# A change to a kernel

A Trainium2 kernel in raw Bass. Each change is traced through the code before it is run; then its result is given, and at the end why.

## The inputs

From the reference program:

~~~python
kernel_name = 'mk_adaln_ffn_d2_seqx_r4_4a1fcb'
~~~

The reference program's inputs, by name, type and shape:

~~~text
x: float32 [16, 256, 256]
itok_B_0_2: int32 [16]
itok_B_0_30: int32 [16]
L0_cond_W1: float32 [256, 64]
L0_cond_b1: float32 [64]
L0_cond_v: float32 [64]
L0_ffn_wg: float32 [32, 256]
L0_ffn_w1: float32 [32, 256, 256]
L0_ffn_w2: float32 [32, 256, 256]
L0_ffn_w3: float32 [32, 256, 256]
L0_ffn_sw1: float32 [256, 256]
L0_ffn_sw2: float32 [256, 256]
L0_ffn_sw3: float32 [256, 256]
L1_cond_W: float32 [32, 256, 256]
L1_cond_b: float32 [32, 256]
L1_ffn_ln1_g: float32 [256]
L1_ffn_ln1_b: float32 [256]
L1_ffn_Wqkv: float32 [256, 768]
L1_ffn_Wproj: float32 [256, 256]
L1_ffn_ln2_g: float32 [256]
L1_ffn_ln2_b: float32 [256]
L1_ffn_Wgate: float32 [256, 8]
L1_ffn_W1: float32 [8, 256, 1024]
L1_ffn_b1: float32 [8, 1024]
L1_ffn_W2: float32 [8, 1024, 256]
L1_ffn_b2: float32 [8, 256]
~~~

## The kernel

This version passes the check below. Parts that the changes do not touch are left out, as marked.

~~~python
from contextlib import ExitStack
import numpy as np
import concourse.bass as bass
from concourse import mybir
F32 = mybir.dt.float32
BF16 = mybir.dt.bfloat16
F32R = mybir.dt.float32r
I32 = mybir.dt.int32
U32 = mybir.dt.uint32
ALU = mybir.AluOpType
ACT = mybir.ActivationFunctionType
AX = mybir.AxisListType
P = 128
B, T, D = 16, 256, 256
N = B * T
NT = N // P
TB = T // P
DC = D // P
A0 = 64
E0, K0, G0, KG0 = 32, 4, 8, 4
CAP0 = int(1.25 * N * K0 / E0)
S0 = E0 * CAP0
# ... lines 23 to 26 left out
H, HD = 16, 16
HP = 32
HG = P // HP
NG = H // HG
EPS = 1e-5
NEG = -1e30
class Mark:
    def __init__(self, sem, value):
        self.sem, self.value = sem, value
class Queue:
    def __init__(self, new_sem, name):
        self.new_sem, self.name = new_sem, name
        self.steps, self.seen, self.last = [], {}, None
    def stage(self, what):
        self.sem, self.count = self.new_sem(f"{self.name}_{what}"), 0
    def wait(self, *marks):
        for m in marks:
            if m is not None and self.seen.get(id(m.sem), 0) < m.value:
                self.seen[id(m.sem)] = m.value
                self.steps.append(lambda e, m=m: e.wait_ge(m.sem, m.value))
    def run(self, fn, *marks):
        self.wait(*marks)
        self.steps.append(fn)
    def mark(self, fn, *marks):
        self.wait(*marks)
        self.count += 1
        self.last = Mark(self.sem, self.count)
        self.steps.append(lambda e, s=self.sem: fn(e).then_inc(s, 1))
        return self.last
    def chain(self, fn, *marks):
        return self.mark(fn, self.last, *marks)
    def play(self, engine):
        for step in self.steps:
            step(engine)
class Lane:
    def __init__(self, sem):
        self.sem, self.count = sem, 0
    def dma(self, queue, fn, *marks):
        queue.wait(*marks)
        self.count += 16
        queue.steps.append(lambda e: fn(e).then_inc(self.sem, 16))
        return Mark(self.sem, self.count)
def wide(ap, axis, shape):
    return ap.unsqueeze(axis).broadcast_to(shape)
def shape_constants():
    p = np.arange(P)
    ident = np.eye(P, dtype=np.float32)
    before = (p[:, None] < p[None, :]).astype(np.float32)
# ... lines 75 to 87 left out
    small = np.concatenate([
        np.tile(np.arange(G0), (P, 1)), np.tile(np.arange(E0), (P, 1)),
        np.tile(np.arange(E0) * CAP0 - S0, (P, 1)), np.tile(np.arange(E1) * CAP1 - S1, (P, 1)),
# ... lines 91 to 98 left out
def bass_adaln_ffn(nc, io, out, debug=None):
    ctx = ExitStack()
    with ctx:
        return _build(nc, ctx, io, out, debug)
def _build(nc, ctx, io, out, debug):
    def sem(name):
        return ctx.enter_context(nc.semaphore(name))
    def lanes(name, n):
        return [Lane(sem(f"{name}{i}")) for i in range(n)]
    def sb(name, shape, dt=F32, scope=ctx):
        return scope.enter_context(nc.sbuf_tensor(name, shape, dt))
    pe, act, dve, pool, sp = (Queue(sem, n) for n in ("pe", "act", "dve", "pool", "sp"))
    engines = [pe, act, dve, pool]
    def stage(name):
        for q in engines:
            q.stage(name)
    def meet(*queues):
        ends = [q.last for q in queues]
        for q in queues:
            q.wait(*ends)
    stage("pool0")
    PS = ctx.enter_context(nc.psum_tensor("banks", [P, 8, 512], F32))
    pooled = nc.dram_tensor("pooled", (N, D), F32, kind="Internal").ap()
    table0 = nc.dram_tensor("table0", (S0, 1), U32, kind="Internal").ap()
    done0 = nc.dram_tensor("done0", (S0 + 1, D), F32, kind="Internal").ap()
    normed = nc.dram_tensor("normed", (N + 1, D), F32, kind="Internal").ap()
    table1 = nc.dram_tensor("table1", (S1, 2), F32, kind="Internal").ap()
    X = sb("X", [P, NT, D])
    BIG = sb("BIG", [P, DC * N])
    XFT = BIG[:, :].rearrange("p (c n) -> p c n", c=DC)
    ident = sb("ident", [P, P])
    before = sb("before", [P, P])
# ... lines 131 to 136 left out
    heads = small[:, G0 + 2 * E0 + E1 + DC:]
    w_pick0 = sb("w_pick0", [P, NT, K0])
    slot0 = sb("slot0", [P, NT, K0], U32)
    pair1 = sb("pair1", [P, NT, K1, 2])
    w_pick1 = pair1[:, :, :, 1]
# ... lines 142 to 154 left out
    def load_x(q, w):
        x_ready[q] = x_in[q].dma(sp, lambda e: e.dma_start(
            X[:, q * 8:q * 8 + w, :], x_v[:, q * 8:q * 8 + w, :]))
# ... lines 158 to 186 left out
    NXF = 4
    xf_out = lanes("xf_out", NXF)
    XF = sb("XF", [P, NXF, TB, D], scope=s)
# ... lines 190 to 224 left out
    M = {}
    def transposes(bank, src, waits):
        for c in range(DC):
            for t in range(TB):
                fn = lambda e, c=c, t=t: e.transpose(PS[:, bank, c * T + t * P:c * T + (t + 1) * P],
                                                     src(t)[:, c * P:(c + 1) * P], ident[:, :])
                if c == DC - 1 and t == TB - 1:
                    return pe.mark(fn, *waits)
                pe.run(fn, *waits)
    def bank2(bank, n=T):
        return PS[:, bank, :].rearrange("p (a n) -> p a n", n=n)
    def p_transpose(b):
        m = transposes(0, lambda t: X[:, TB * b + t, :], [c_base, x_ready[b // 4], M.get(("xT", b - 1))])
        M["xT", b] = act.mark(lambda e: e.activation(xT[:, b % 2, :, :], bank2(0), ACT.Copy), m, M.get(("hid", b - 2)))
    def p_hidden(b):
        for c in range(DC):
            fn = lambda e, c=c: e.matmul(PS[0:A0, 1, 0:T], w1c[:, c, :], xT[:, b % 2, c, :], start=(c == 0), stop=(c == DC - 1))
            if c < DC - 1:
                pe.run(fn, M["xT", b], M.get(("aT", b - 1)), c_cond)
        M["hid", b] = m = pe.mark(fn)
        M["aT", b] = act.mark(lambda e: e.activation(aT[:, b % 2, :], PS[0:A0, 1, 0:T], ACT.Tanh, bias=b1c[:, 0:1]),
                              m, c_cond, M.get(("sc", b - 2)))
    def p_mask(b):
        i = b % 2
        dve.mark(lambda e: e.scalar_tensor_tensor(mask[:, i, :, :], poolc[:, 1, :, :], kind[:, 0, b:b + 1],
                                                  poolc[:, 0, :, :], ALU.mult, ALU.add), M.get(("msc", b - 2)))
        M["mask", b] = dve.chain(lambda e: e.scalar_tensor_tensor(mask[:, i, :, :], poolc[:, 2, :, :], kind[:, 1, b:b + 1],
                                                                  mask[:, i, :, :], ALU.mult, ALU.add))
    def p_scores(b):
        i = b % 2
        M["sc", b] = m = pe.mark(lambda e: e.matmul(PS[:, 2, 0:T], vb[:, :], aT[:, i, :], start=True, stop=True),
                                 M["aT", b], m_vb, M.get(("msc", b - 1)))
        M["msc", b] = dve.mark(lambda e: e.tensor_tensor(msc[:, i, :, :], mask[:, i, :, :], wide(PS[:, 2, 0:T], 1, [P, TB, T]),
                                                         ALU.add), m, M["mask", b], M.get(("exp", b - 2)))
        m = dve.chain(lambda e: e.tensor_reduce(nmax[:, i, :], msc[:, i, :, :], AX.X, ALU.max, negate=True))
        for c in range(TB):
            m2 = act.mark(lambda e, c=c: e.activation(pr[:, i, c, :], msc[:, i, c, :], ACT.Exp, bias=nmax[:, i, c:c + 1],
                                                      accum_out=psum_[:, i, c:c + 1]), m, M.get(("prT_pe", b - 2)),
                          M.get(("pinv", b - 2)))
        M["exp", b] = m2
# ... lines 265 to 293 left out
    def p_turn_back(b):
        m = transposes(5, lambda t: XF[:, b % NXF, t, :], [M["XF", b], M.get(("XFT", b - 1))])
        M["XFT_pe", b] = m
        M["XFT", b] = act.mark(lambda e: e.activation(XFT[:, :, b * T:(b + 1) * T], bank2(5), ACT.Copy), m)
    R = 4
    class Router:
# ... lines 300 to 315 left out
        def choose(self, g, logits, m_logits):
# ... lines 317 to 324 left out
            if self.groups:
                G = self.groups
# ... lines 327 to 339 left out
                SG = [P, R, G, E // G]
# ... lines 341 to 364 left out
        def rank(self, g, bank):
# ... lines 366 to 381 left out
            M["slot" + self.tag, g] = dve.chain(lambda e: e.tensor_scalar(
                self.slots[:, t0:t0 + R, :], self.sf[:, :, :], float(self.cap * E), None, ALU.add))
    router0 = Router(region, "0", E0, K0, G0, CAP0, base0, w_pick0, slot0)
    GB = R // TB
    scat0 = Lane(sem("scat0"))
# ... lines 387 to 399 left out
    def p_dispatch(b):
        if b % GB != GB - 1:
            return
        g = b // GB
        router0.rank(g, 7)
        for bb in range(b - GB + 1, b + 1):
            for t in range(TB):
                for k in range(K0):
                    M["scat0"] = scat0.dma(pool, lambda e, bb=bb, t=t, k=k: e.indirect_dma_start(
                        table0, bass.IndirectOffsetOnAxis(ap=slot0[:, TB * bb + t, k:k + 1], axis=0),
                        token[:, TB * bb + t:TB * bb + t + 1].bitcast(U32), None, bounds_check=S0 - 1, oob_is_err=False),
                        M["slot0", g], filled0, c_base)
# ... lines 412 to 429 left out
    NXE = 3
    CH = 512
    NCH = N // CH
# ... lines 433 to 442 left out
    def split(hi, lo, x, hi_marks, lo_marks=()):
        m_hi = act.mark(lambda e: e.activation(hi, x, ACT.Copy), *hi_marks)
        m_lo = dve.mark(lambda e: e.tensor_tensor(lo, x, hi.bitcast(F32), ALU.subtract), m_hi, *lo_marks)
        return m_hi, m_lo
    def product(o, a, b, start, stop, marked, *waits):
        for k, (i, j) in enumerate(((0, 0), (0, 1), (1, 0))):
            fn = lambda e, k=k, i=i, j=j: e.matmul(o, a[i], b[j], start=start and k == 0, stop=stop and k == 2,
                                                   skip_group_check=True)
            if marked and k == 2:
                return pe.mark(fn)
            pe.run(fn, *waits)
    parts = [(0, k) for k in range(NCH)] + [(n + 1, 0) for n in range(E0)]
    NPT = len(parts)
    W0, U, Dn = {}, {}, {}
    def load_w0(j):
        names = ("L0_ffn_sw1", "L0_ffn_sw3", "L0_ffn_sw2") if j == 0 else ("L0_ffn_w1", "L0_ffn_w3", "L0_ffn_w2")
        for i, name in enumerate(names):
            src = io[name] if j == 0 else io[name][j - 1]
            W0[j] = w_in[j % NW0].dma(sp, lambda e, i=i, src=src: e.dma_start(
                w0[:, j % NW0, i, :].rearrange("p (c f) -> p c f", c=DC), src.rearrange("(c p) f -> p c f", p=P)),
                *[M.get(("w_split", j - NW0, q)) for q in range(3)])
    def split_w(j, i):
        if j > E0:
            return
        flat = lambda t: t[:, j % 2, i, :, :].rearrange("p c f -> p (c f)")
        free = Dn.get(j - 2) if i == 2 else U.get(j - 2)
        _, M["w_split", j, i] = split(flat(hi_w), flat(lo_w), w0[:, j % NW0, i, :], [W0[j], free])
# ... lines 470 to 473 left out
    XE, O = {}, {}
    def load_xe(n):
        for i in range(NS0):
            XE[n] = xe_in[n % NXE].dma(pool, lambda e, i=i: e.indirect_dma_start(
                xe[:, n % NXE, i, :], None, pooled, bass.IndirectOffsetOnAxis(ap=idx0[:, n, i:i + 1], axis=0)),
                m_idx0, *all_stored, M.get(("turned", n - NXE)))
    TURN, OUT = 4, 6
    t_free, o_free, free_h, hidden_free = [None] * 2, [None] * 2, [None] * 2, [None] * 2
    def tokens_x(k):
        i = k % 2
        for c in range(DC):
            _, M["x", k, c] = split(
                hi_x[:, i, c * CH:(c + 1) * CH], lo_x[:, i, c * CH:(c + 1) * CH], XFT[:, c, k * CH:(k + 1) * CH],
                [M.get(("up", k - 2))])
# ... lines 488 to 506 left out
    def up_unit(pt, hc, q, w):
# ... lines 508 to 522 left out
        def finish():
            dst = (slice(None), pt % 2, hc, slice(q * w, (q + 1) * w))
            _, M["h", pt, hc, q] = split(hi_h[dst], lo_h[dst], hidden[:, i, 0:w],
                                                            [m2, M.get(("down", pt - 2))])
            hidden_free[i] = M["h", pt, hc, q]
        flush()
        waiting.append(finish)
        M["up", pt] = U[j] = m
    def flush():
        while waiting:
            waiting.pop(0)()
    def down_pair(pt, u):
        j = parts[pt][0]
        n_tiles = (CH if j == 0 else CAP0) // P
        tiles = range(2 * u, min(2 * u + 2, n_tiles))
        if not tiles:
            return
        bank = OUT + u % 2
        ready = [M.get(("h", pt, hc, q)) for hc in range(2) for q in range(2)]
        for i in tiles:
            for hc in range(2):
                m = product(PS[:, bank, (i % 2) * D:(i % 2 + 1) * D], [t[:, pt % 2, hc, i * P:(i + 1) * P] for t in (hi_h, lo_h)],
                            [t[:, j % 2, 2, hc, :] for t in (hi_w, lo_w)], hc == 0, hc == 1, i == tiles[-1] and hc == 1,
                            *ready, M["w_split", j, 2], o_free[u % 2])
        w = len(tiles)
        if j == 0:
            tt = parts[pt][1] * n_tiles + 2 * u
            o_free[u % 2] = dve.mark(lambda e: e.tensor_tensor(X[:, tt:tt + 2, :], X[:, tt:tt + 2, :], bank2(bank), ALU.add), m)
        else:
            n = j - 1
            o_free[u % 2] = M["res", n, u] = dve.mark(lambda e: e.tensor_copy(
                res[:, n % 2, 2 * u:2 * u + w, :], PS[:, bank, 0:w * D].rearrange("p (a n) -> p a n", n=D)), m, O.get(n - 2))
        M["down", pt] = Dn[j] = m
    def store_res(n):
        O[n] = res_out[n % 2].dma(sp, lambda e: e.dma_start(
            done0[n * CAP0:(n + 1) * CAP0, :].rearrange("(p s) d -> p s d", p=P), res[:, n % 2, :, :]),
            *[M["res", n, u] for u in range(3)])
    for i in range(3):
        split_w(0, i)
    load_w0(NW0)
    tokens_x(0)
    for n in range(2):
        load_xe(n)
    for pt in range(NPT + 1):
        if pt < NPT:
            j, k = parts[pt]
            if j:
                for h in range(4):
                    up_unit(pt, h // 2, h % 2, CAP0 // 2)
                    if h < 2:
                        split_w(j + 1, h)
                if j + 1 < E0:
                    load_xe(j + 1)
            else:
                for h in range(2):
                    up_unit(pt, h, 0, CH)
                    if k == NCH - 1:
                        split_w(1, h)
        flush_now = pt >= NPT - 1
        if flush_now:
            flush()
        nxt = pt + 1
        turning = nxt < NPT and parts[nxt][0] > 0
        if turning:
            turn_xe(parts[nxt][0] - 1, range(2))
        elif nxt < NPT:
            tokens_x(nxt)
        if pt > 0:
            down_pair(pt - 1, 0)
        if turning:
            turn_xe(parts[nxt][0] - 1, range(2, 3))
        if pt > 0:
            down_pair(pt - 1, 1)
            down_pair(pt - 1, 2)
            if parts[pt - 1][0]:
                store_res(parts[pt - 1][0] - 1)
        if pt < NPT and (j or k == NCH - 1):
            split_w(j + 1, 2)
            if j + 1 + NW0 <= E0:
                load_w0(j + 1 + NW0)
    all_done0 = [O[E0 - 2], O[E0 - 1]]
    layer0.close()
    stage("attn")
    meet(pe, act, dve, pool)
    region = ExitStack()
    ctx.enter_context(region)
    s = region
    ends = (pe.last, act.last, dve.last, pool.last)
    for q in (sp, pool, act, dve):
        q.wait(*ends, *all_done0)
    NGA = 2
    G0b = sb("G0b", [P, NGA, TB, K0, D], scope=s)
    WS = sb("WS", [P, 2, DC, D], scope=s)
    BS = sb("BS", [P, 2, D], scope=s)
    wqkv = sb("wqkv", [P, DC, 3 * D], scope=s)
    wproj = sb("wproj", [P, DC, D], scope=s)
    wgate = sb("wgate", [P, DC, E1], scope=s)
    lng = sb("lng", [P, 4, DC], scope=s)
    ropec = sb("ropec", [P, TB, 2, 2, HD // 2], scope=s)
    causal_f = sb("causal_f", [P, P], scope=s)
    causal = sb("causal", [P, HG, P], BF16, scope=s)
    ident_b = sb("ident_b", [P, P], BF16, scope=s)
    x1T = sb("x1T", [P, DC, T], scope=s)
    XC = sb("XC", [P, 3, TB, D], scope=s)
    st = sb("st", [P, 2, TB, 6], scope=s)
    mv = sb("mv", [P, 2, TB, 2], scope=s)
    ve = sb("ve", [P, 2, TB], scope=s)
    rs = sb("rs", [P, 2, TB], scope=s)
    xn = sb("xn", [P, TB, D], scope=s)
    hT1 = sb("hT1", [P, DC, T], scope=s)
    NP_ = 4
    QK = sb("QK", [P, TB, 2, H, NP_, HD], F32R, s)
    VP = sb("VP", [P, 2, TB, H, HP], scope=s)
    rm = sb("rm", [P, 2, 2, 2, H, HD], scope=s)
    HQ = P // (NP_ * HD)
    qT = sb("qT", [P, NG, HG // HQ, T], F32R, s)
    kT = sb("kT", [P, NG, HG // HQ, T], F32R, s)
    NPN = 2
    smax = sb("smax", [P, NPN, 2 * HG], scope=s)
    PN = sb("PN", [P, NPN, 3, 512], scope=s)
    PT = sb("PT", [P, NPN, 3, 512], scope=s)
    oT = sb("oT", [P, 2, NG, T], scope=s)
    rsum = sb("rsum", [P, TB, H], scope=s)
    at = sb("at", [P, TB, H, HD], scope=s)
    atT = sb("atT", [P, DC, T], scope=s)
    XR = sb("XR", [P, 2, TB, D], scope=s)
    NXN = 2
    XN2 = sb("XN2", [P, NXN, TB, D], scope=s)
    h2T = atT
    lgs = sb("lgs", [P, R * E1], scope=s)
    router1 = Router(region, "1", E1, K1, 0, CAP1, base1, w_pick1, slot1)
    gat0 = lanes("gat0_", NGA)
    ws_in = lanes("ws_in", 2)
    scat1 = Lane(sem("scat1"))
    xn_out = lanes("xn_out", NXN)
    base_out = Lane(sem("base_out"))
    attn_in = Lane(sem("attn_in"))
    out_v = out.rearrange("b (c p) d -> p (b c) d", p=P)
    for dst, src in ((causal_f[:, :], io["c_causal"]),
                     (wqkv[:, :, :], io["L1_ffn_WqkvT"].rearrange("(c p) f -> p c f", p=P)),
                     (wproj[:, :, :], io["L1_ffn_Wproj"].rearrange("(c p) f -> p c f", p=P)),
                     (wgate[:, :, :], io["L1_ffn_Wgate"].rearrange("(c p) f -> p c f", p=P)),
                     (lng[:, :, :], io["ln_cols"]), (ropec[:, :, :, :, :], io["c_rope"])):
        c_attn = attn_in.dma(sp, lambda e, d=dst, s_=src: e.dma_start(d, s_))
    W_all = io["L1_cond_W"].rearrange("c i o -> (c i) o")
    w1e_in = lanes("w1e_in", 2)
    W1E = {}
    def load_w1e(n, *marks):
        v = BIG[:, (n % 2) * N:(n % 2 + 1) * N]
        w1e_in[n % 2].dma(sp, lambda e: e.dma_start(v[:, 0:DC * F1].rearrange("p (c f) -> p c f", c=DC),
                                                    io["L1_ffn_W1"][n].rearrange("(c p) f -> p c f", p=P)), *marks)
        W1E[n] = w1e_in[n % 2].dma(sp, lambda e: e.dma_start(v[:, DC * F1:].rearrange("p (c f) -> p c f", f=D),
                                                             io["L1_ffn_W2"][n].rearrange("(c p) f -> p c f", p=P)))
    load_w1e(0)
    load_w1e(1)
    errands = []
    def run_errands(n):
        for _ in range(min(n, len(errands))):
            errands.pop(0)()
    def gather(b):
        def result(t, k):
            M["g0", b] = gat0[b % NGA].dma(pool, lambda e: e.indirect_dma_start(
                G0b[:, b % NGA, t, k, :], None, done0,
                bass.IndirectOffsetOnAxis(ap=slot0[:, TB * b + t, k:k + 1], axis=0)), M.get(("comb", b - NGA)), fill_end)
        def matrix(c):
            ws_in[b % 2].dma(pool, lambda e: e.indirect_dma_start(
                WS[:, b % 2, c, :], None, W_all, bass.IndirectOffsetOnAxis(ap=cat_row[:, b, c:c + 1], axis=0)),
                M.get(("xc_pe", b - 2)))
        def bias():
            M["ws", b] = ws_in[b % 2].dma(pool, lambda e: e.indirect_dma_start(
                BS[:, b % 2, :], None, io["L1_cond_b"], bass.IndirectOffsetOnAxis(ap=cat_id[:, b:b + 1], axis=0)),
                M.get(("xc", b - 2)))
        for t in range(TB):
            for k in range(K0):
                errands.append(lambda t=t, k=k: result(t, k))
        for c in range(DC):
            errands.append(lambda c=c: matrix(c))
        errands.append(bias)
    gather(0)
    run_errands(8)
    m_vp0 = pool.mark(lambda e: e.memset(VP[:, :, :, :, :], 0.0))
    m_vp0 = pool.mark(lambda e: e.memset(VP[:, :, :, :, HD:HD + 1], 1.0), m_vp0)
    run_errands(99)
    gather(1)
    run_errands(99)
    for j in range(HG):
        dve.mark(lambda e, j=j: e.tensor_copy(causal[:, j, :], causal_f[:, :]), c_attn)
    m_causal = dve.mark(lambda e: e.tensor_copy(ident_b[:, :], ident[:, :]))
    TBANK, OBANK, LBANK = 3, 5, 6
    light_free = [None, None]
    lcount = [0]
    def light():
        i = lcount[0] % 2
        lcount[0] += 1
        return i, LBANK + i, light_free[i]
    def combine(b, half=None):
        for t in range(TB) if half is None else (half,):
            tt = TB * b + t
            for k in range(K0):
                M["comb", b] = dve.chain(lambda e, t=t, k=k, tt=tt: e.scalar_tensor_tensor(
                    X[:, tt, :], G0b[:, b % NGA, t, k, :], w_pick0[:, tt, k:k + 1], X[:, tt, :], ALU.mult, ALU.add),
                    M["g0", b])
    def a_turn(b):
        i, bank, free = light()
        m = transposes(bank, lambda t: X[:, TB * b + t, :], [M["comb", b], free])
        light_free[i] = M["x1T", b] = act.mark(lambda e: e.activation(x1T[:, :, :], bank2(bank), ACT.Copy),
                                               m, M.get(("xc_pe", b - 1)))
    def tokens_by(bank, src, w, waits):
        for t in range(TB):
            for c in range(DC):
                fn = lambda e, t=t, c=c: e.matmul(PS[:, bank, t * D:(t + 1) * D], src[:, c, t * P:(t + 1) * P], w(c),
                                                  start=(c == 0), stop=(c == DC - 1))
                if t == TB - 1 and c == DC - 1:
                    return pe.mark(fn)
                pe.run(fn, *waits)
    pending = [[], []]
    def run_pending():
        pending.append([])
        for f in pending.pop(0):
            f()
    def norm(src, j, dst, dst_free, then):
        for t in range(TB):
            dve.mark(lambda e, t=t: e.bn_stats(st[:, j, t, :], src[:, t, :]), dve.last)
        for t in range(TB):
            dve.chain(lambda e, t=t: e.bn_aggr(mv[:, j, t, :], st[:, j, t, :]))
        m = dve.chain(lambda e: e.tensor_scalar(ve[:, j, :], mv[:, j, :, 1], EPS, None, ALU.add))
        m = pool.mark(lambda e: e.tensor_tensor(rs[:, j, :], ve[:, j, :], nhalf[:, :], ALU.pow), m, m_nhalf)
        def scale():
            for t in range(TB):
                m2 = dve.mark(lambda e, t=t: e.tensor_scalar(dst[:, t, :], src[:, t, :], mv[:, j, t, 0:1], rs[:, j, t:t + 1],
                                                             ALU.subtract, ALU.mult), m, *dst_free)
            then(m2)
        pending[-1].append(scale)
    def a_matrix(b):
        i, bank, free = light()
        M["xc_pe", b] = m = tokens_by(bank, x1T, lambda c: WS[:, b % 2, c, :], [M["x1T", b], M["ws", b], free])
        light_free[i] = M["xc", b] = dve.mark(lambda e: e.tensor_tensor(
            XC[:, b % 3, :, :], bank2(bank), wide(BS[:, b % 2, :], 1, [P, TB, D]), ALU.add), m, M.get(("xr", b - 3)))
        norm(XC[:, b % 3, :, :], 0, xn, [M.get(("xn_pe", b - 1))], lambda m: M.update({("xn", b): m}))
    def affine_turn(src, waits, j, dst, dst_free):
        i, bank, free = light()
        m = transposes(bank, src, [*waits, free])
        for c in range(DC):
            light_free[i] = act.mark(lambda e, c=c: e.activation(
                dst[:, c, :], PS[:, bank, c * T:(c + 1) * T], ACT.Identity,
                bias=lng[:, j + 1, c:c + 1], scale=lng[:, j, c:c + 1]), m, dst_free, c_attn)
        return m, light_free[i]
    def a_norm_turn(b):
        M["xn_pe", b], M["hT1", b] = affine_turn(lambda t: xn[:, t, :], [M["xn", b]], 0, hT1, M.get(("v_pe", b - 1)))
    def a_qk(b, t):
        i, bank, free = light()
        for c in range(DC):
            fn = lambda e, c=c: e.matmul(PS[:, bank, :], hT1[:, c, t * P:(t + 1) * P], wqkv[:, c, 0:2 * D],
                                         start=(c == 0), stop=(c == DC - 1))
            if c < DC - 1:
                pe.run(fn, M["hT1", b], free, c_attn)
        m = pe.mark(fn)
        halves = "p q (h a f) -> p q (h a) f"
        src = PS[:, bank, :].rearrange("p (q h f) -> p q h f", q=2, f=HD // 2)
        for cs in range(2):
            m1 = dve.mark(lambda e, cs=cs: e.tensor_tensor(
                rm[:, t, cs, :, :, :].rearrange("p q h (a f) -> p q (h a) f", a=2), src,
                wide(ropec[:, t, cs, :, :], 2, [P, 2, 2 * H, HD // 2]), ALU.mult), m, M.get(("qk_split", b - 1, t)), c_attn)
        light_free[i] = m1
        h8 = HD // 2
        dst = rm[:, t, 0, :, :, :]
        pool.mark(lambda e: e.tensor_tensor(dst[:, :, :, 0:h8], rm[:, t, 0, :, :, 0:h8], rm[:, t, 1, :, :, h8:], ALU.subtract),
                  m1)
        M["qk", b, t] = pool.mark(lambda e: e.tensor_tensor(
            dst[:, :, :, h8:], rm[:, t, 1, :, :, 0:h8], rm[:, t, 0, :, :, h8:], ALU.add))
    def a_split_qk(b, t):
        for q in range(2):
            x = wide(rm[:, t, 0, q, :, :], 2, [P, H, 2, HD])
            hi, lo = ((QK[:, t, q, :, 0::2, :], QK[:, t, q, :, 1::2, :]) if q == 0 else
                      (QK[:, t, q, :, 0:2, :], QK[:, t, q, :, 2:4, :]))
            _, M["qk_split", b, t] = split(hi, lo, x, [M["qk", b, t], M.get(("qk_pe", b - 1))])
    def a_v(b):
        i, bank, free = light()
        M["v_pe", b] = m = tokens_by(bank, hT1, lambda c: wqkv[:, c, 2 * D:3 * D], [M["hT1", b], free])
        light_free[i] = M["vp", b] = act.mark(lambda e: e.activation(
            VP[:, b % 2, :, :, 0:HD], PS[:, bank, :].rearrange("p (t h f) -> p t h f", t=TB, h=H), ACT.Copy), m,
            m_vp0, M.get(("pv", b - 2)))
    def a_turn_heads(b, q, g):
        i, bank, free = light()
        for x in range(HG // HQ):
            for t in range(TB):
                h0 = g * HG + x * HQ
                fn = lambda e, x=x, t=t, h0=h0: e.transpose(
                    PS[:, bank, x * T + t * P:x * T + (t + 1) * P],
                    QK[:, t, q, h0:h0 + HQ, :, :].rearrange("p h s f -> p (h s f)").bitcast(F32), ident[:, :])
                if not (x == HG // HQ - 1 and t == TB - 1):
                    pe.run(fn, M["qk_split", b, 0], M["qk_split", b, 1], free)
        M["qk_pe", b] = m = pe.mark(fn)
        if q == 0:
            light_free[i] = M["qT", b, g] = act.mark(lambda e: e.activation(
                qT[:, g, :, :], bank2(bank), ACT.Copy), m, M.get(("scores", b - 1, g)))
        else:
            light_free[i] = M["kT", b, g] = dve.mark(lambda e: e.tensor_copy(
                kT[:, g, :, :], bank2(bank)), m, M.get(("scores", b - 1, g)))
    s_free = [None] * 3
    def open_masked(b, g, part, o, mask):
        pe.run(lambda e: e.matmul(o, ident_b[:, :], mask, start=True, stop=False, skip_group_check=True),
               s_free[part], m_causal, M["qT", b, g], M["kT", b, g])
    def scores(b, g):
        slot = g % NPN
        rows_ = P // HQ
        head = lambda t_, j, c0, c1: t_[(j % HQ) * rows_:(j % HQ + 1) * rows_, g, j // HQ, c0:c1]
        marks = [None] * 3
        for r in range(HQ):
            open_masked(b, g, r, PS[:, r, :].rearrange("p (x h k) -> p x h k", x=2, h=2)[:, :, 1, :], causal[:, 0:2, :])
            for x in range(2):
                fn = lambda e, x=x, r=r: e.matmul(PS[:, r, x * T:(x + 1) * T], head(qT, r + 2 * x, P, T), head(kT, r + 2 * x, 0, T),
                                                  start=False, stop=True, skip_group_check=True)
                if x == 0:
                    pe.run(fn)
            marks[r] = pe.mark(fn)
            if r == 0:
                open_masked(b, g, 2, PS[:, 2, :].rearrange("p (x k) -> p x k", x=HG), causal[:, :, :])
            pe.wait(marks[2])
            for j in (r, r + 2):
                fn = lambda e, j=j: e.matmul(PS[:, 2, j * P:(j + 1) * P], head(qT, j, 0, P), head(kT, j, 0, P),
                                             start=False, stop=True, skip_group_check=True)
                if j == r:
                    pe.run(fn)
            marks[2] = pe.mark(fn)
        for part in range(3):
            heads_, col = (2, 2 * part) if part < 2 else (HG, HG)
            M["smax", b, g, part] = dve.mark(lambda e, part=part, col=col, heads_=heads_: e.tensor_reduce(
                smax[:, slot, col:col + heads_], PS[:, part, :].rearrange("p (x k) -> p x k", x=heads_), AX.X, ALU.max, negate=True),
                marks[part], M.get(("exp", slot)))
        M["scores", b, g] = pe.last
    def exponentials(b, g, part):
        slot = g % NPN
        heads_, width, col = (2, T, 2 * part) if part < 2 else (HG, P, HG)
        for x in range(heads_):
            s_free[part] = act.mark(lambda e, x=x: e.activation(
                PN[:, slot, part, x * width:(x + 1) * width], PS[:, part, x * width:(x + 1) * width], ACT.Exp,
                bias=smax[:, slot, col + x:col + x + 1]), M["smax", b, g, part], M.get(("turned_p", slot)))
        M["exp", slot] = M["exp", b, g] = s_free[part]
    t_free1 = [None, None]
    tcount = [0]
    def turn_p(b, g, part):
        slot = g % NPN
        i = tcount[0] % 2
        tcount[0] += 1
        bank = TBANK + i
        if part < 2:
            srcs = []
            for x in range(2):
                j = part + 2 * x
                srcs += [PN[:, slot, 2, j * P:(j + 1) * P], PN[:, slot, part, x * T:x * T + P]]
        else:
            srcs = [PN[:, slot, j % 2, (j // 2) * T + P:(j // 2 + 1) * T] for j in range(HG)]
        for k, src in enumerate(srcs):
            fn = lambda e, k=k, src=src: e.transpose(PS[:, bank, k * P:(k + 1) * P], src, ident[:, :])
            if k < HG - 1:
                pe.run(fn, M["exp", b, g], t_free1[i])
        m = pe.mark(fn)
        if part < 2:
            t_free1[i] = act.mark(lambda e: e.activation(PT[:, slot, part, :], PS[:, bank, :], ACT.Copy), m, M.get(("pv", slot)))
        else:
            t_free1[i] = dve.mark(lambda e: e.tensor_copy(PT[:, slot, part, :], PS[:, bank, :]), m, M.get(("pv", slot)))
        M["PT", b, g, part] = t_free1[i]
        M["turned_p", slot] = m
    o_free1 = [None]
    def values(b, g):
        slot = g % NPN
        for j in range(HG):
            hh = g * HG + j
            rows_ = slice(HP * j, HP * (j + 1))
            pe.run(lambda e, hh=hh, j=j, rows_=rows_: e.matmul(
                PS[rows_, OBANK, 0:T], VP[:, b % 2, 0, hh, :], PT[:, slot, j % 2, (j // 2) * T:(j // 2 + 1) * T],
                start=True, stop=False, skip_group_check=True), *[M["PT", b, g, q] for q in range(3)], o_free1[0], M["vp", b])
            fn = lambda e, hh=hh, j=j, rows_=rows_: e.matmul(
                PS[rows_, OBANK, P:T], VP[:, b % 2, 1, hh, :], PT[:, slot, 2, j * P:(j + 1) * P],
                start=False, stop=True, skip_group_check=True)
            if j < HG - 1:
                pe.run(fn)
        M["pv", b] = M["pv", slot] = m = pe.mark(fn)
        o_free1[0] = M["oT", b] = act.mark(lambda e: e.activation(oT[:, b % 2, g, :], PS[:, OBANK, 0:T], ACT.Copy), m, M.get(("o_pe", b - 2)))
    def a_outputs(b, t):
        i, bank, free = light()
        for g in range(NG):
            fn = lambda e, g=g: e.transpose(PS[:, bank, g * P:(g + 1) * P], oT[:, b % 2, g, t * P:(t + 1) * P], ident[:, :])
            if g < NG - 1:
                pe.run(fn, M["oT", b], free)
        M["o_pe", b] = m = pe.mark(fn)
        v = PS[:, bank, :].rearrange("p (h f) -> p h f", h=H)
        dve.mark(lambda e: e.reciprocal(rsum[:, t, :], v[:, :, HD]), m)
        light_free[i] = M["at", b] = dve.chain(lambda e: e.tensor_tensor(
            at[:, t, :, :], v[:, :, 0:HD], wide(rsum[:, t, :], 2, [P, H, HD]), ALU.mult), M.get(("at_pe", b - 1)))
    def a_out_turn(b):
        i, bank, free = light()
        M["at_pe", b] = m = transposes(bank, lambda t: at[:, t, :, :].rearrange("p h f -> p (h f)"), [M["at", b], free])
        light_free[i] = M["atT", b] = act.mark(lambda e: e.activation(atT[:, :, :], bank2(bank), ACT.Copy), m, M.get(("proj", b - 1)), M.get(("lg1", b - 1)))
    def a_proj(b):
        i, bank, free = light()
        M["proj", b] = m = tokens_by(bank, atT, lambda c: wproj[:, c, :], [M["atT", b], free])
        j = b % 2
        light_free[i] = M["xr", b] = dve.mark(lambda e: e.tensor_tensor(XR[:, j, :, :], bank2(bank), XC[:, b % 3, :, :], ALU.add),
                                              m, M.get(("base", b - 2)))
        def store(m2):
            M["xn2", b] = m2
            M["xn_out", b] = xn_out[b % NXN].dma(sp, lambda e: e.dma_start(
                normed[b * T:(b + 1) * T, :].rearrange("(c p) d -> p c d", p=P), XN2[:, b % NXN, :, :]), m2)
        norm(XR[:, j, :, :], 1, XN2[:, b % NXN, :, :], [M.get(("xn_out", b - NXN)), M.get(("xn2_pe", b - NXN))], store)
        M["base", b] = pool.mark(lambda e: e.tensor_tensor(X[:, TB * b:TB * b + TB, :], X[:, TB * b:TB * b + TB, :], XR[:, j, :, :], ALU.add),
                                 M["xr", b])
        M["base_out"] = base_out.dma(sp, lambda e: e.dma_start(out_v[:, TB * b:TB * b + TB, :], X[:, TB * b:TB * b + TB, :]), M["base", b])
    def a_gate_turn(b):
        M["xn2_pe", b], M["h2T", b] = affine_turn(lambda t: XN2[:, b % NXN, t, :], [M["xn2", b]], 2, h2T, M.get(("lg1", b - 1)))
    def a_gate(b):
        i, bank, free = light()
        for t in range(TB):
            for c in range(DC):
                fn = lambda e, t=t, c=c: e.matmul(PS[:, bank, t * E1:(t + 1) * E1], h2T[:, c, t * P:(t + 1) * P], wgate[:, c, :],
                                                  start=(c == 0), stop=(c == DC - 1))
                if not (t == TB - 1 and c == DC - 1):
                    pe.run(fn, M["h2T", b], free)
        M["lg1", b] = pe.mark(fn)
        half = (b % GB) * TB * E1
        light_free[i] = dve.mark(lambda e: e.tensor_copy(lgs[:, half:half + TB * E1], PS[:, bank, 0:TB * E1]), M["lg1", b], dve.last)
    def a_choose(b):
        if b % GB == GB - 1:
            router1.choose(b // GB, lgs[:, :].rearrange("p (r e) -> p r e", r=R), dve.last)
    def a_dispatch(b):
        if b % GB != GB - 1:
            return
        g = b // GB
        i, bank, free = light()
        pe.wait(free)
        router1.rank(g, bank)
        light_free[i] = M["slot1", g]
        def entry(tt, k):
            M["scat1"] = scat1.dma(pool, lambda e: e.indirect_dma_start(
                table1, bass.IndirectOffsetOnAxis(ap=slot1[:, tt, k:k + 1], axis=0),
                pair1[:, tt, k, :], None, bounds_check=S1 - 1, oob_is_err=False), M["slot1", g], M["w1", g], m_pair, filled1)
        for tt in range(g * R, (g + 1) * R):
            for k in range(K1):
                errands.append(lambda tt=tt, k=k: entry(tt, k))
    def light_stages(b, g, gap):
        run_pending()
        for f, off in PLAN[g, gap]:
            if 0 <= b + off < B and not (b < 0 and f is gather):
                f(b + off)
        run_errands(2)
    turn = lambda q, g: lambda b: a_turn_heads(b, q, g)
    turn = lambda q, g: lambda b: a_turn_heads(b, q, g)
    PLAN = {
        (0, 0): [(a_turn, 1), (turn(0, 1), 0)],
        (0, 1): [(a_gate_turn, -2)],
        (0, 2): [(a_matrix, 1), (turn(1, 1), 0)],
        (0, 3): [(a_gate, -2)],
        (1, 0): [(turn(0, 2), 0), (lambda b: combine(b, 0) if b > 1 else None, 2)],
        (1, 1): [(a_norm_turn, 1)],
        (1, 2): [(turn(1, 2), 0), (a_choose, -2)],
        (1, 3): [(lambda b: a_qk(b, 0), 1)],
        (2, 0): [(lambda b: a_outputs(b, 0), -1), (lambda b: a_outputs(b, 1), -1), (lambda b: combine(b, 1) if b > 1 else None, 2)],
        (2, 1): [(turn(0, 3), 0), (lambda b: a_qk(b, 1), 1)],
        (2, 2): [(turn(1, 3), 0), (a_out_turn, -1)],
        (2, 3): [(a_dispatch, -2), (a_v, 1)],
        (3, 0): [(lambda b: a_split_qk(b, 0), 1), (lambda b: a_split_qk(b, 1), 1), (a_proj, -1)],
        (3, 1): [],
        (3, 2): [(turn(0, 0), 1), (gather, 3)],
        (3, 3): [(turn(1, 0), 1)],
    }
    combine(0)
    combine(1)
    gather(2)
    for g in range(NG):
        for gap in range(4):
            light_stages(-1, g, gap)
    for b in range(B + 2):
        for g in range(NG):
            b1, g1 = (b, g - 1) if g >= 1 else (b - 1, g - 1 + NG)
            b2, g2 = (b, g - 2) if g >= 2 else (b - 1, g - 2 + NG)
            if b < B:
                scores(b, g)
            light_stages(b, g, 0)
            if b < B:
                exponentials(b, g, 0)
            if 0 <= b1 < B:
                turn_p(b1, g1, 0)
                turn_p(b1, g1, 1)
            if b < B:
                exponentials(b, g, 1)
            light_stages(b, g, 1)
            if 0 <= b1 < B:
                turn_p(b1, g1, 2)
            if b < B:
                exponentials(b, g, 2)
            light_stages(b, g, 2)
            if 0 <= b2 < B:
                values(b2, g2)
            light_stages(b, g, 3)
    run_errands(99)
    region.close()
    stage("experts1")
    meet(pe, act, dve, pool)
    region = ExitStack()
    ctx.enter_context(region)
    s = region
    ends = (pe.last, act.last, dve.last, pool.last)
    all_normed = [M["xn_out", b] for b in range(B - NXN, B)]
    for q in (sp, pool, act, dve):
        q.wait(*ends, *all_normed, M["base_out"])
    HS = 512
    NH = CAP1 // HS
    NS1 = HS // P
    FC = F1 // P
    tab = sb("tab", [P, E1, CAP1 // P, 2], scope=s)
    xe1 = X[:, 0:3 * NS1, :].rearrange("p (u i) d -> p u i d", u=3)
    res1 = X[:, 3 * NS1:6 * NS1, :].rearrange("p (u i) d -> p u i d", u=3)
    hi_w1, lo_w1 = (sb(n, [P, 2, 2 * DC * F1], F32R, s) for n in ("hi_w1", "lo_w1"))
    hi_x1, lo_x1 = (sb(n, [P, 2, DC, HS], F32R, s) for n in ("hi_x1", "lo_x1"))
    hi_h1, lo_h1 = (sb(n, [P, FC, HS], F32R, s) for n in ("hi_h1", "lo_h1"))
    x1 = sb("x1", [P, 2, HS], scope=s)
    NHF = 3
    hidden1 = sb("hidden1", [P, NHF, HS], scope=s)
    b1s = sb("b1s", [P, E1, FC], scope=s)
    b2s = sb("b2s", [P, 2, D], scope=s)
    lng1 = sb("lng1", [P, 4, DC], scope=s)
    xe1_in = lanes("xe1_in", 3)
    b2_in = lanes("b2_in", 2)
    res1_out = lanes("res1_out", 3)
    tab_in = Lane(sem("tab_in")).dma(sp, lambda e: e.dma_start(
        tab[:, :, :, :], table1.rearrange("(e p i) w -> p e i w", e=E1, p=P)), M["scat1"])
    e1_in = Lane(sem("e1_in"))
    e1_in.dma(sp, lambda e: e.dma_start(b1s[:, :, :], io["b1_cols"]))
    c_e1 = e1_in.dma(sp, lambda e: e.dma_start(lng1[:, :, :], io["ln_cols"]))
    units = [(n, h) for n in range(E1) for h in range(NH)]
    X1, B2, O1 = {}, {}, {}
    def who(n, h, i):
        return tab[:, n, h * NS1 + i, 0:1].bitcast(U32)
    def load1(u):
        n, h = units[u]
        for i in range(NS1):
            X1[u] = xe1_in[u % 3].dma(pool, lambda e, i=i: e.indirect_dma_start(
                xe1[:, u % 3, i, :], None, normed, bass.IndirectOffsetOnAxis(ap=who(n, h, i), axis=0)),
                tab_in, M.get(("t1", u - 3)), fill_end)
        if h == 0:
            B2[n] = b2_in[n % 2].dma(sp, lambda e: e.dma_start(b2s[:, n % 2, :], io["L1_ffn_b2"][n].partition_broadcast(P)),
                                     M.get(("r1", u - NH - 1)))
    NWQ = 8
    WQ = 2 * DC * F1 // NWQ
    def split_w1(n, k):
        if n >= E1:
            return
        cols = slice(k * WQ, (k + 1) * WQ)
        free = M.get(("u1", NH * (n - 1) - 1)) if k < NWQ // 2 else M.get(("d1", NH * (n - 1) - 1))
        _, M["w1_split", n] = split(hi_w1[:, n % 2, cols], lo_w1[:, n % 2, cols],
                                    BIG[:, (n % 2) * N + k * WQ:(n % 2) * N + (k + 1) * WQ], [W1E[n], free])
    tb_free, x1_free = [None, None], [None, None]
    def turn1(u):
        for c in range(DC):
            for i in range(NS1):
                fn = lambda e, c=c, i=i: e.transpose(PS[:, c, i * P:(i + 1) * P], xe1[:, u % 3, i, c * P:(c + 1) * P], ident[:, :])
                if i < NS1 - 1:
                    pe.run(fn, X1[u], tb_free[c])
            m = pe.mark(fn)
            tb_free[c] = dve.mark(lambda e, c=c: e.tensor_scalar(
                x1[:, c, :], PS[:, c, :], lng1[:, 2, c:c + 1], lng1[:, 3, c:c + 1], ALU.mult, ALU.add),
                m, c_e1, x1_free[c])
            _, M["x1eT", u, c] = split(hi_x1[:, u % 2, c, :], lo_x1[:, u % 2, c, :], x1[:, c, :],
                                       [tb_free[c], M.get(("u1", u - 2))])
            x1_free[c] = M["x1eT", u, c]
        M["t1", u] = m
    ub_free, hf_free = [None] * 3, [None] * NHF
    ub = [0]
    waiting1 = []
    def up1(u):
        n, h = units[u]
        for f in range(FC):
            k, hs = ub[0] % 3, ub[0] % NHF
            ub[0] += 1
            for c in range(DC):
                col = c * F1 + f * P
                m = product(PS[:, 2 + k, :], [t[:, n % 2, col:col + P] for t in (hi_w1, lo_w1)],
                            [t[:, u % 2, c, :] for t in (hi_x1, lo_x1)], c == 0, c == DC - 1, c == DC - 1,
                            M["w1_split", n], M["x1eT", u, 0], M["x1eT", u, 1], ub_free[k])
            ub_free[k] = mh = act.mark(lambda e, f=f, k=k, hs=hs: e.activation(
                hidden1[:, hs, :], PS[:, 2 + k, :], ACT.Gelu, bias=b1s[:, n, f:f + 1]), m, c_e1, hf_free[hs])
            def finish(f=f, hs=hs, mh=mh):
                _, M["h1", u, f] = split(hi_h1[:, f, :], lo_h1[:, f, :], hidden1[:, hs, :], [mh, M.get(("d1", u - 1))])
                hf_free[hs] = M["h1", u, f]
            if waiting1:
                waiting1.pop()()
            waiting1.append(finish)
            if f % 2:
                split_w1(n + 1, h * NWQ // 2 + f // 2)
        waiting1.pop()()
        M["u1", u] = m
    db_free = [None, None]
    def down1(u):
        n, h = units[u]
        for f in range(FC):
            for i in range(NS1):
                col = DC * F1 + f * D
                last = f == FC - 1 and i % 2 == 1
                m = product(PS[:, 5 + i // 2, (i % 2) * D:(i % 2 + 1) * D], [t[:, f, i * P:(i + 1) * P] for t in (hi_h1, lo_h1)],
                            [t[:, n % 2, col:col + D] for t in (hi_w1, lo_w1)], f == 0 and i % 2 == 0, last, last,
                            M["h1", u, f], db_free[i // 2])
                if last:
                    done(u, i // 2, m)
        M["d1", u] = m
    def done(u, q, m):
        n, h = units[u]
        db_free[q] = M["r1", u] = dve.mark(lambda e: e.tensor_tensor(
            res1[:, u % 3, 2 * q:2 * q + 2, :], bank2(5 + q), wide(b2s[:, n % 2, :], 1, [P, 2, D]), ALU.add),
            m, B2[n], O1.get(u - 3))
        for i in range(2 * q, 2 * q + 2):
            mg = dve.mark(lambda e, i=i: e.tensor_scalar(res1[:, u % 3, i, :], res1[:, u % 3, i, :],
                                                         tab[:, n, h * NS1 + i, 1:2], None, ALU.mult), M["r1", u])
            O1[u] = res1_out[u % 3].dma(pool, lambda e, i=i: e.indirect_dma_start(
                out_rows, bass.IndirectOffsetOnAxis(ap=who(n, h, i), axis=0), res1[:, u % 3, i, :], None,
                bounds_check=N - 1, oob_is_err=False, compute_op=ALU.add),
                mg, M["base_out"], *[O1.get(v) for v in range(u - 2 - h, u - h)])
    out_rows = out.rearrange("b t d -> (b t) d")
    load1(0)
    load1(1)
    for k in range(NWQ):
        split_w1(0, k)
    turn1(0)
    for u in range(len(units)):
        n, h = units[u]
        up1(u)
        if u + 1 < len(units):
            turn1(u + 1)
        if u + 2 < len(units):
            load1(u + 2)
        down1(u)
        if h == NH - 1 and n + 2 < E1:
            load_w1e(n + 2, M["w1_split", n])
    sp.wait(*[O1[u] for u in range(len(units) - 3, len(units))], M["base_out"], fill_end, filled0, filled1,
            *all_done0, *all_stored, *all_normed, M["scat0"], M["scat1"])
# ... lines 1158 to 1160 left out
    def _(e):
        sp.play(e)
    @block.gpsimd
    def _(e):
        pool.play(e)
    @block.tensor
    def _(e):
        pe.play(e)
    @block.scalar
    def _(e):
        act.play(e)
    @block.vector
    def _(e):
        dve.play(e)
# ... lines 1175 to 1188 left out
def kernel(**inputs):
    import concourse.bacc as _bacc
    from concourse.bass_utils import run_bass_kernel_spmd as _run
    nc = _bacc.Bacc("TRN2", target_bir_lowering=False, num_devices=1)
    arrays = lay_out(inputs)
    io = {k: nc.dram_tensor(f"in_{k}", v.shape, mybir.dt.from_np(v.dtype), kind="ExternalInput").ap() for k, v in arrays.items()}
    out = nc.dram_tensor("out_0", (B, T, D), F32, kind="ExternalOutput").ap()
    bass_adaln_ffn(nc, io, out)
    r = _run(nc, [{f"in_{k}": v for k, v in arrays.items()}], core_ids=[0])
    return r.results[0]["out_0"]
~~~

## The check

Each version is built for the chip and then run in the instruction-level simulator with its race detector on. The run must end, and the outputs must be finite and agree with the reference within bounds. A version can fail by a data race, a semaphore race, a deadlock, NaN or inf, wrong values, a read of memory that it has not written, or a refusal by the build. The simulator fills memory that was never written with NaN and refuses most reads of bytes that still belong to an earlier tile.

## Change 1, to the kernel above

~~~diff
--- before.py
+++ after.py
@@ -970,21 +970,21 @@
     turn = lambda q, g: lambda b: a_turn_heads(b, q, g)
     PLAN = {
         (0, 0): [(a_turn, 1), (turn(0, 1), 0)],
-        (0, 1): [(a_gate_turn, -2)],
-        (0, 2): [(a_matrix, 1), (turn(1, 1), 0)],
+        (0, 1): [(turn(1, 1), 0), (a_gate_turn, -2)],
+        (0, 2): [(a_matrix, 1)],
         (0, 3): [(a_gate, -2)],
         (1, 0): [(turn(0, 2), 0), (lambda b: combine(b, 0) if b > 1 else None, 2)],
-        (1, 1): [(a_norm_turn, 1)],
-        (1, 2): [(turn(1, 2), 0), (a_choose, -2)],
+        (1, 1): [(turn(1, 2), 0)],
+        (1, 2): [(a_norm_turn, 1), (a_choose, -2)],
         (1, 3): [(lambda b: a_qk(b, 0), 1)],
         (2, 0): [(lambda b: a_outputs(b, 0), -1), (lambda b: a_outputs(b, 1), -1), (lambda b: combine(b, 1) if b > 1 else None, 2)],
-        (2, 1): [(turn(0, 3), 0), (lambda b: a_qk(b, 1), 1)],
-        (2, 2): [(turn(1, 3), 0), (a_out_turn, -1)],
-        (2, 3): [(a_dispatch, -2), (a_v, 1)],
-        (3, 0): [(lambda b: a_split_qk(b, 0), 1), (lambda b: a_split_qk(b, 1), 1), (a_proj, -1)],
-        (3, 1): [],
-        (3, 2): [(turn(0, 0), 1), (gather, 3)],
-        (3, 3): [(turn(1, 0), 1)],
+        (2, 1): [(turn(0, 3), 0), (turn(1, 3), 0)],
+        (2, 2): [(lambda b: a_qk(b, 1), 1), (a_out_turn, -1)],
+        (2, 3): [(a_v, 1)],
+        (3, 0): [(a_proj, -1), (lambda b: a_split_qk(b, 0), 1), (lambda b: a_split_qk(b, 1), 1)],
+        (3, 1): [(a_dispatch, -2), (turn(0, 0), 1)],
+        (3, 2): [(turn(1, 0), 1), (gather, 3)],
+        (3, 3): [],
     }
     combine(0)
     combine(1)
~~~

### Trace

1. The diff changes only `PLAN`, in order:
 - (0,1)/(0,2): `turn(1, 1)` goes one gap earlier, ahead of `a_gate_turn`. Touches kT, QK, one light bank.
 - (1,1)/(1,2): `turn(1, 2)` one gap earlier; `a_norm_turn` one later. Touches kT, xn, hT1, light banks.
 - (2,1)/(2,2): `turn(1, 3)` one gap earlier, `a_qk(b, 1)` one later. Touches kT, rm.
 - (2,3): `a_dispatch` leaves and goes to (3,1). Touches the errand list, slot1, table1, a light bank.
 - (3,0): `a_proj` precedes the two `a_split_qk`. Touches atT, XR, QK.
 - (3,1) to (3,3): `turn(0, 0)` and `turn(1, 0)` one gap earlier; `gather` stays at (3,2).

2. The kT/qT turns. `scores(b, g)` looks up `M["qT", b, g], M["kT", b, g]`. For g=1 both are now set by (0,1); g=2 by (1,1); g=3 by (2,1); g=0 of the next b by (3,2). Each precedes its `scores` call. Could a kT copy overtake readers of the old kT? It waits on `M.get(("scores", b - 1, g))`. For `turn(1, 0)` at offset 1 this is scores(b,0), recorded at g=0 of the same trip. Closed by that mark.

3. QK. `a_split_qk` for b+1 at (3,0) waits on `M.get(("qk_pe", b - 1))`, i.e. qk_pe of the current b. The last turn of b is now `turn(1, 3)` at (2,1), so the mark is the final one. `turn(0, 0)` at (3,1) finds both `qk_split` marks from (3,0). Writers and readers of QK are ordered.

4. xn and hT1. `a_matrix` at (0,2) calls `norm`, which appends `scale` to `pending[-1]`. The list has two entries, so (0,3) pops the older one and (1,0) runs `scale`, setting `M["xn", b]`. `a_norm_turn` at (1,2) comes after. Its write to hT1 waits for `v_pe` of the previous block, and `a_qk(b, 0)` at (1,3) follows. `a_qk(b, 1)` at (2,2) still precedes the splits at (3,0); its rm write waits on the previous `qk_split`.

5. atT and the light banks. `a_proj` still follows `a_out_turn` at (2,2) and waits `M["atT", b]`. Its `scale` now runs at (3,2), as before, since the gap is the same. Each `light()` user takes the next of banks 6 and 7 with the latest `light_free`, whichever order the calls come in, so reordering hands each the right free mark. Each wait names a mark recorded earlier in trace order, so none of these moves can form a cycle.

6. The router. `a_dispatch(b-2)` at (3,1) comes after `a_choose` at (1,2), and the next choose is two trips later. The bodies of `choose` and most of `rank` are left out; on the printed order slot1 of group g is written before its errands are issued, by `M["slot1", g]`.

7. The errand list. `a_dispatch` appends R*K1 entries and `light_stages` runs two errands at the end of every gap. K1's definition is left out. NH*512 columns per expert and `range(u - 2 - h, u - h)` ordering adds between experts suggest several picks per token; K1=2 fits and gives 4*2=8 entries. `gather` appends 8 results (t0 k0..3, then t1 k0..3), 2 matrices and 1 bias.

8. By hand, before the change, trip b=3 (dispatch of block 1, gather of block 6): 8 entries at (2,3); 2 run there, 2 at (3,0), 2 at (3,1), leaving 2. At (3,2) 11 join. Runs up to b=4 (0,3): 2+2+8=12, so 2 entries and 10 gather errands, which include all 8 results. `combine(6, 0)` at (1,0) then finds `M["g0", 6]` at the eighth result.

9. After the change: 8 entries at (3,1), 2 run there, 6 left. At (3,2) 11 join. (3,2), (3,3) and (0,0) use up the 6. (0,1) issues t0 k0,k1; (0,2) t0 k2,k3; (0,3) t1 k0,k1. Then (1,0) calls `combine(6, 0)` before its own `run_errands(2)`. Question: what does its `M["g0", b]` hold? The mark of the sixth result. Lane gat0[0] served blocks 0, 2, 4: 24 DMAs, value 384. The sixth gives 480; the full count is 512.

10. Does 480 prove that the four t0 rows have landed? The remaining results t1 k2,k3 are issued right after, on the same lane: `M["g0", b] = gat0[b % NGA].dma(pool, ...)`. Their only waits are `M.get(("comb", b - NGA))` and `fill_end`, both already seen by the pool queue for this block; nothing makes them wait for the DVE's wait at 480. So up to eight DMAs of 16 increments each are in flight against a wait for 480, and increments of the seventh and eighth can complete it while part of an earlier one is missing. The Trainium skill's DMA page states this: each engine posts its own +1, and a wait on a shared semaphore can pass on a later DMA's early increments. Issue on one pool queue gives no completion order, by the same page. The suspicion holds.

11. Middle and last trips. Even b has no dispatch, so 12 runs cover all 8 results. Odd b = 3, 5, ..., 11 repeat step 9 for blocks 6, 8, ..., 14; at b=13 `gather(16)` is filtered by `b + off < B`. `combine(b, 1)` at (2,0) finds the eighth mark, so t1 itself is waited for in full. The matrix and bias errands finish long before `a_matrix` of that block.

12. Weighing: queue, bank and buffer order elsewhere holds, and no lookup misses its key. The remaining fault is the partial-count wait in `combine(b, 0)`, present in the instruction stream on every schedule given K1=2. Wrong or stale reads of G0b would only follow if the later increments arrive early; the ambiguous wait itself is what the detector meets first. Forecast: a semaphore race on gat0, at block 6.

Verdict before the run: it fails with a semaphore race (chance of passing: 12 in 100).

### Result

The version failed with a semaphore race.

~~~text
SemaphoreRace: DVE (I-19857) waits for semaphore $135 gat0_0 >= 480, which can be met by Pool (I-1701) (incremented it to 400), Pool (I-1704) (incremented it to 416), Pool (I-1709) (incremented it to 432), Pool (I-1712) (incremented it to 448), Pool (I-1715) (incremented it to 464), Pool (I-1718) (incremented it to 480) and also by Pool (I-1709) (incremented it to 432), Pool (I-1712) (incremented it to 448), Pool (I-1715) (incremented it to 464), Pool (I-1718) (incremented it to 480), Pool (I-1721) (incremented it to 496), Pool (I-1724) (incremented it to 512): on hardware the wait may pass after either.
~~~

## Trying a fix

Steps 8 to 10 found it: `gat0_0` reaches 480 at the sixth result of block 6, while the incrementers to 496 and 512 are the seventh and eighth. A repair must queue all `gather` results before dispatch errands; moving `gather` ahead keeps the new places of `a_dispatch` and the turns.

~~~diff
--- before.py
+++ after.py
@@ -983,6 +983,6 @@
         (2, 3): [(a_v, 1)],
         (3, 0): [(a_proj, -1), (lambda b: a_split_qk(b, 0), 1), (lambda b: a_split_qk(b, 1), 1)],
-        (3, 1): [(a_dispatch, -2), (turn(0, 0), 1)],
-        (3, 2): [(turn(1, 0), 1), (gather, 3)],
+        (3, 1): [(gather, 3), (a_dispatch, -2), (turn(0, 0), 1)],
+        (3, 2): [(turn(1, 0), 1)],
         (3, 3): [],
     }
~~~

The list is empty by (3,1), so the eight results go out at (3,1), (3,2), (3,3) and (0,0), before `combine(b, 0)` at (1,0), which then waits for 512. With K1 likely 2, the matrices, bias and dispatch entries add 11 errands and drain by (1,2). The earlier gather's `comb`, `xc_pe` and `xc` marks are already recorded. The left-out router bodies, or a second fault in the moved turns that the race hid, remain the risk. Chance of passing: 88 in 100.

The patched version passed the check.

The pass bears out that `combine(6, 0)` now waits for the full count; the patched version was not run on a chip. It cures the fault. It gives up `gather` at (3,2) and puts 11 errands ahead of the dispatch scatters. "must queue all `gather` results before dispatch errands" is too strong: the first kernel passed with `a_dispatch` at (2,3), ahead of `gather`. That is another place to mend, though it takes back a line of the change. The drain count guesses K1=2.

## Why change 1 failed

A wait for a count on a semaphore that several DMAs share shows that the DMAs it counts have landed only if every DMA that it does not count is ordered after the wait, or after the increments that the wait counted. The seventh and eighth results are ordered after neither. By the Trainium skill's DMA page each engine posts its own +1, so such a wait can pass early; on a chip that can leave G0b stale. No chip run shows it.

Before the change, dispatch at (2,3) left only two entries ahead of the gather, so every row was issued before `combine(b, 0)` took its mark.

The trace in hindsight. The forecast was right, by the real cause. Steps 9 and 10 decided it, and both hold.

K1=2 in step 7 was inferred, since its definition is left out; the message's six increments up to the awaited value agree with it. Steps 2 to 5 (turns, pending list, light banks) are not contradicted, and the patched version keeps those moves. Step 6 rested on left-out parts of `choose` and `rank`. The pass of the patched version shows no second fault behind the race.

To carry over. When a reordered plan shares a first-in-first-out errand queue drained at a fixed rate, count which DMAs of a slot are issued before the consumer looks up their mark: a wait below the slot's full count, with later DMAs free on the same semaphore, proves no particular row landed.
